# Two capacity-limited mixture-of-experts layers around an attention layer

A Trainium2 kernel in raw Bass, and a series of changes to it. Each change is traced through the code, then its result is given.

`build` runs `experts`, `attention`, `experts` again and `weighted_sum`, each in its own `nc.Block()`s, with the tokens held in `x` throughout. In `experts` the vector engine picks the top eight gates per token and builds one-hot tiles in four slots. The scalar and tensor engines sum those tiles into a PSUM bank, from which the vector engine makes the lists `take` and `put`, by which the gpsimd queue gathers token rows and scatters expert outputs to DRAM. The vector engine's steps are counted on `dv`, and the other engines wait for fixed counts of it; the one-hot slots are handed over by `dv`, `oh`, `oh_a` and `inv`. `weighted_sum` adds the weighted expert rows to `x`, even slices on the vector engine and odd ones through the scalar and tensor engines, and the sync queue stores each slice once its semaphore has the count.

## The inputs

The reference program's inputs, by name, type and shape:

~~~text
L0_attn_x: float32 [8, 256, 128]
L0_attn_w_qkv: float32 [3072, 128]
L0_attn_w_fproj: float32 [64, 32]
L0_attn_b_fproj: float32 [64]
L0_attn_w_out: float32 [128, 1024]
L0_attn_b_out: float32 [128]
L0_ffn_wg: float32 [64, 128]
L0_ffn_shared_w1: float32 [768, 128]
L0_ffn_shared_w2: float32 [128, 384]
L0_ffn_expert_w1: float32 [64, 768, 128]
L0_ffn_expert_w2: float32 [64, 128, 384]
~~~

## The kernel

This version passes the check below. Parts that the changes do not touch are left out, as marked.

~~~python
from contextlib import ExitStack
import numpy as np
import concourse.bass as bass
from concourse import mybir
F32 = mybir.dt.float32
BF16 = mybir.dt.bfloat16
I32 = mybir.dt.int32
U32 = mybir.dt.uint32
ALU = mybir.AluOpType
ACT = mybir.ActivationFunctionType
AX = mybir.AxisListType
P = 128
BATCH, SEQ, DIM = 8, 256, 128
TOKENS = BATCH * SEQ
TILES = TOKENS // P
TPB = SEQ // P
HEADS, DH, FREQS = 16, 64, 16
INNER = HEADS * DH
PAIRS = HEADS // 2
SCALE = DH ** -0.5
EXPERTS, TOPK, FFN, CAPACITY = 64, 8, 384, 160
FC = FFN // P
WCOLS = 2 * FFN + FC * DIM
PLACES = EXPERTS * CAPACITY
COLS = PLACES // P
GE = 4
GT = GE * CAPACITY // P
GW = GE * CAPACITY
STEP_GROUPS = 2
STEP_EXPERTS = STEP_GROUPS * GE
STEPS = EXPERTS // STEP_EXPERTS
BLK = 512
BLOCKS = TOKENS // BLK
TPBLK = BLK // P
YROWS = TOKENS * TOPK
YB = 2
RANK_CAP = 240.0
FAR = 32768.0
EPS_LN = 1e-5
# ... lines 40 to 43 left out
def experts(nc, x, wk, consts, w, ydram, xn_dram, ps, tag):
    wexp, shw, wg = w
    ident, iota_e, iota_p, iota_c, before, ones_bf, tokp1, zeros = consts
    with ExitStack() as ctx:
        def sb(name, shape, dt=F32):
            return ctx.enter_context(nc.sbuf_tensor(f"{tag}_{name}", shape, dt))
        def sem(name):
            return ctx.enter_context(nc.semaphore(f"{tag}_{name}"))
# ... lines 52 to 58 left out
        with ExitStack() as rctx:
            def rsb(name, shape, dt=F32):
                return rctx.enter_context(nc.sbuf_tensor(f"{tag}_{name}", shape, dt))
            def rsem(name):
                return rctx.enter_context(nc.semaphore(f"{tag}_{name}"))
# ... lines 64 to 116 left out
            LOGB = (0, 1, 6, 7)
            RANKB, TRB, HB, OB, INVB = 0, 2, 2, 6, 7
            OHB = 4
            OT = TILES // OHB
            QUARTERS = 4
            QC = TILES * TOPK // QUARTERS
            QUARTERS_AFTER = {3: (0, 1), 4: (2,), 5: (3,)}
            VARIANCE, LESS_MAX, GATES, CHOSEN, SUMMED, PLACED = 3, 6, 9, 12, 18, 36
            with nc.Block() as block:
                @block.sync
                def _(sp):
                    sp.dma_start(shsb[:, :], shw).then_inc(w_in, 16)
                    sp.dma_start(wgsb[:, :], wg).then_inc(w_in, 16)
                    for e in range(STEP_EXPERTS):
                        sp.dma_start(ring[:, e, :], wexp[e]).then_inc(w_landed[e], 16)
                    sp.wait_ge(normed, BLOCKS)
                    sp.dma_start(xn_dram.rearrange("(t p) d -> p t d", p=P), xn[:, :, :]).then_inc(xn_stored, 16)
                    y0 = ydram.rearrange("(c p r) d -> c p (r d)", p=P, r=TOPK)
                    for c in range(TILES):
                        sp.dma_start(y0[c], zeros[:, :]).then_inc(zeroed, 16)
                    sp.wait_ge(w_in, 32)
                @block.gpsimd
                def _(pool):
                    nc.gpsimd.memset(pexp[:, :], -0.5).then_inc(pconst, 1)
                    nc.gpsimd.memset(pre[:, :, 0:8, :], 0.0).then_inc(pconst, 1)
                    nc.gpsimd.iota(rowc[:, :, :].rearrange("p t k -> p (t k)"), [[1, TILES * TOPK]], base=0,
                                   channel_multiplier=0, allow_small_or_imprecise_dtypes=True).then_inc(pconst, 1)
                    pool.wait_ge(pconst, 1)
                    pool.wait_ge(dv, VARIANCE)
                    nc.gpsimd.tensor_tensor(st[:, 1, :], st[:, 0, :], pexp[:, :], ALU.pow).then_inc(rstd, 1)
                    for c in range(FC * BLOCKS):
                        b, f = c // FC, c % FC
                        pool.wait_ge(sh_c, c + 1)
                        nc.gpsimd.tensor_tensor(hid[:, b % 2, f, :], hid[:, b % 2, f, :], sil[:, c % 2, :],
                                                ALU.mult).then_inc(sh_a, 1)
                @block.vector
                def _(v):
                    n = [0]
                    def step(ins):
                        n[0] += 1
                        ins.then_inc(dv, 1)
                        v.wait_ge(dv, n[0])
                    def bc(ap, m):
                        return ap.unsqueeze(2).to_broadcast([P, TILES, m])
# ... lines 161 to 169 left out
                    for c in range(BLOCKS):
                        a = slice(c * TPBLK, (c + 1) * TPBLK)
                        nc.vector.tensor_tensor(xn[:, a, :], xn[:, a, :],
                                                st[:, 1, a].unsqueeze(2).to_broadcast([P, TPBLK, DIM]),
                                                ALU.mult).then_inc(normed, 1)
                    for c in range(0, BLOCKS, 2):
                        v.wait_ge(tps, c + 1)
# ... lines 177 to 186 left out
                            work[:, a, :], l, sm[:, 0, a].unsqueeze(2).to_broadcast([P, 8, EXPERTS]), ALU.subtract)
                    step(last)
                    v.wait_ge(exped, 1)
                    step(nc.vector.tensor_reduce(sm[:, 1, :], gate[:, :, :], AX.X, ALU.add))
                    step(nc.vector.reciprocal(sm[:, 2, :], sm[:, 1, :]))
                    step(nc.vector.tensor_tensor(gate[:, :, :], gate[:, :, :], bc(sm[:, 2, :], EXPERTS), ALU.mult))
                    assert n[0] == GATES
                    for t in range(TILES):
                        last = nc.vector.max(top[:, t, :], gate[:, t, :])
                    step(last)
                    for t in range(TILES):
                        last = nc.vector.max_index(topi[:, t, :], top[:, t, :], gate[:, t, :])
                    step(last)
                    step(nc.vector.tensor_copy(topf[:, :, :], topi[:, :, :]))
                    assert n[0] == CHOSEN
                    for t in range(TILES):
                        last = nc.vector.match_replace(work[:, t, :], top[:, t, :], gate[:, t, :], -1.0)
                    step(last)
                    step(nc.vector.tensor_scalar(pre[:, 0, 8:, :], work[:, :, :], 0.0, None, ALU.is_lt))
                    nc.vector.tensor_copy(mask[:, :, :], pre[:, 0, 8:, :])
                    v.wait_ge(pconst, 2)
                    for i, s in enumerate((1, 2, 4, 8)):
                        a, b = i % 2, (i + 1) % 2
                        step(nc.vector.tensor_tensor(pre[:, b, 8:, :], pre[:, a, 8:, :],
                                                     pre[:, a, 8 - s:8 - s + TILES, :], ALU.add))
                    assert n[0] == SUMMED
                    step(nc.vector.tensor_reduce(sm[:, 0, :], top[:, :, :], AX.X, ALU.add))
                    step(nc.vector.tensor_scalar(sm[:, 0, :], sm[:, 0, :], EPS_F32, None, ALU.max))
                    step(nc.vector.reciprocal(sm[:, 1, :], sm[:, 0, :]))
                    step(nc.vector.scalar_tensor_tensor(wk[:, :, :], top[:, :, :], 0.5, bc(sm[:, 1, :], TOPK),
                                                        ALU.mult, ALU.mult))
                    hv = hit[:, :, :, :].rearrange("p t k e -> p (t k) e")
# ... lines 219 to 243 left out
                                                 far[:, :, :].rearrange("p t k -> p (t k)"), ALU.add))
                    nc.vector.tensor_scalar(lo_i[:, 0, :], pli[:, :], P - 1, None, ALU.bitwise_and)
                    step(nc.vector.tensor_scalar(lo_i[:, 1, :], pli[:, :], 7, None, ALU.logical_shift_right))
                    step(nc.vector.tensor_copy(lo[:, :, :, :].rearrange("p a t k -> p a (t k)"), lo_i[:, :, :]))
                    v.wait_ge(pconst, 3)
                    base = n[0]
                    assert base == PLACED, base
                    with v.Fori(0, OT) as i:
                        for h in range(OHB):
                            t = OHB * i + h
                            v.wait_ge(inv, t + 1)
                            lo_t = lo[:, :, bass.ds(t, 1), :]
                            def bk(ap, m):
                                return ap.to_broadcast([P, m, TOPK])
                            nc.vector.tensor_tensor(oh_p[:, h, :, :], iota_p[:, :, :], bk(lo_t[:, 0, :, :], P),
                                                    ALU.is_equal)
                            nc.vector.tensor_tensor(oh_m[:, h, :, :], iota_c[:, :, :], bk(lo_t[:, 1, :, :], COLS),
                                                    ALU.is_equal).then_inc(dv, 1)
                            v.wait_ge(dv, base + t + 1)
                            nc.vector.tensor_tensor(oh_c[:, h, COLS:, :], oh_m[:, h, :, :],
                                                    bk(rowc[:, bass.ds(t, 1), :], COLS), ALU.mult).then_inc(oh, 1)
                    n[0] = base + TILES
                    v.wait_ge(inv, TILES + OHB)
                    step(nc.vector.tensor_copy(tf[:, 0:2, :].rearrange("p a c -> p (a c)"), ps[:, INVB, 0:2 * COLS]))
                    step(nc.vector.tensor_copy(ti[:, 0, :], tf[:, 1, :]))
                    nc.vector.tensor_scalar(ti[:, 1, :], ti[:, 0, :], 3, None, ALU.logical_shift_right)
                    step(nc.vector.tensor_scalar(ti[:, 2, :], ti[:, 0, :], TOPK - 1, None, ALU.bitwise_and))
                    step(nc.vector.tensor_copy(tf[:, 2:4, :], ti[:, 1:3, :]))
                    step(nc.vector.scalar_tensor_tensor(tf[:, 4, :], tf[:, 2, :], float(P), tf[:, 0, :],
                                                        ALU.mult, ALU.add))
                    step(nc.vector.tensor_scalar(tf[:, 4, :], tf[:, 4, :], -1.0, None, ALU.add))
                    nc.vector.tensor_scalar(take[:, :], tf[:, 4, :], 0.0, None, ALU.max)
                    step(nc.vector.scalar_tensor_tensor(tf[:, 5, :], tf[:, 4, :], float(TOPK), tf[:, 3, :],
                                                        ALU.mult, ALU.add))
                    step(nc.vector.tensor_scalar(tf[:, 4, :], tf[:, 0, :], 0.5, FAR, ALU.is_lt, ALU.mult))
                    step(nc.vector.tensor_tensor(put[:, :], tf[:, 5, :], tf[:, 4, :], ALU.add))
                RANKS_AT = 6
                @block.tensor
                def _(pe):
                    for t in range(TILES):
                        if t % 4 == 0:
                            pe.wait_ge(normed, t // 4 + 1)
                        mm = nc.tensor.transpose(ps[:, TRB + t // 4, (t % 4) * P:(t % 4 + 1) * P], xn[:, t, :],
                                                 ident[:, :])
                        if t % 4 == 3:
                            mm.then_inc(tps, 1)
                    pe.wait_ge(w_in, 32)
                    for t in range(TILES):
# ... lines 292 to 298 left out
                    def clear():
                        pe.wait_ge(dv, LESS_MAX)
                        nc.tensor.matmul(ps[:, INVB, 0:2 * COLS], zeros[:, 0:P // 2].bitcast(BF16),
                                         zeros[:, 0:COLS].bitcast(BF16), start=True, stop=True
                                         ).then_inc(inv, OHB)
                    def up(c):
                        b, f, h = c // FC, c % FC, c % 2
# ... lines 306 to 326 left out
                    def ranks():
                        pe.wait_ge(dv, SUMMED)
                        for t in range(TILES):
                            o = ps[:, RANKB + t // 8, (t % 8) * EXPERTS:(t % 8 + 1) * EXPERTS]
# ... lines 331 to 344 left out
                    with pe.Fori(0, OT) as i:
                        for h in range(OHB):
                            pe.wait_ge(oh, OHB * i + h + 1)
                            pe.wait_ge(oh_a, OHB * i + h + 1)
                            for k in range(TOPK):
                                mm = nc.tensor.matmul(ps[:, INVB, 0:2 * COLS], oh_p[:, h, :, k], oh_c[:, h, :, k],
                                                      start=False, stop=False, skip_group_check=True)
                            mm.then_inc(inv, 1)
                @block.scalar
                def _(act):
                    for c in range(1, BLOCKS, 2):
                        act.wait_ge(tps, c + 1)
                        nc.scalar.copy(xnT[:, c * BLK:(c + 1) * BLK], ps[:, TRB + c, :]).then_inc(tsa, 1)
                    act.wait_ge(dv, LESS_MAX)
                    nc.scalar.activation(gate[:, :, :], work[:, :, :], ACT.Exp).then_inc(exped, 1)
                    def repeat(q):
                        act.wait_ge(dv, CHOSEN)
                        nc.scalar.copy(
                            topr[:, :, :, :].rearrange("p t k e -> p (t k) e")[:, q * QC:(q + 1) * QC],
                            topf[:, :, :].rearrange("p t k -> p (t k)")[:, q * QC:(q + 1) * QC].unsqueeze(
                                2).to_broadcast([P, QC, EXPERTS])).then_inc(topr_in, 1)
                    def half_down(b):
                        act.wait_ge(sh_o, b + 1)
                        nc.scalar.mul(half_shared[:, b * 4:(b + 1) * 4, :].rearrange("p t d -> p (t d)"), ps[:, OB, :],
                                      0.5).then_inc(sh_x, 1)
                    for c in range(FC * BLOCKS):
                        b, f = c // FC, c % FC
                        act.wait_ge(sh_h, c + 1)
                        if c >= 2:
                            act.wait_ge(sh_a, c - 1)
                        nc.scalar.activation(sil[:, c % 2, :], ps[:, HB + 2 * (c % 2) + 1, :], ACT.Silu)
                        if b >= 2:
                            act.wait_ge(sh_o, b - 1)
                        nc.scalar.copy(hid[:, b % 2, f, :], ps[:, HB + 2 * (c % 2), :]).then_inc(sh_c, 1)
                        for q in QUARTERS_AFTER.get(c, ()):
                            repeat(q)
                        if c % FC == FC - 1 and b >= 1:
                            half_down(b - 1)
                    half_down(BLOCKS - 1)
                    with act.Fori(0, OT) as i:
                        for h in range(OHB):
                            act.wait_ge(dv, PLACED + OHB * i + h + 1)
                            nc.scalar.mul(oh_c[:, h, 0:COLS, :], oh_m[:, h, :, :], tokp1[:, 0:1]).then_inc(oh_a, 1)
        with ExitStack() as ectx:
            def esb(name, shape, dt=F32):
                return ectx.enter_context(nc.sbuf_tensor(f"{tag}_{name}", shape, dt))
            def esem(name):
                return ectx.enter_context(nc.semaphore(f"{tag}_{name}"))
            SG = STEP_GROUPS
# ... lines 394 to 415 left out
            XB, HB, OB, GB = 0, 2, 6, 7
            with nc.Block() as block:
                @block.sync
                def _(sp):
                    with sp.Fori(1, STEPS) as i:
                        for e in range(STEP_EXPERTS):
                            sp.wait_ge(ob, STEP_EXPERTS * (i - 1) + e + 1)
                            sp.dma_start(ring[:, e, :], wexp[bass.ds(STEP_EXPERTS * i + e, 1), :, :].rearrange(
                                "e p c -> (e p) c")).then_inc(w_landed[e], 16)
                @block.gpsimd
                def _(pool):
                    def gather(i, g):
                        G = SG * i + g
                        after(pool, xg_t, G - 1)
                        pool.wait_ge(xn_stored, 16)
                        nc.gpsimd.tensor_copy(tk[:, g, :], take[:, bass.ds(G * GT, GT)]).then_inc(tk_in, 1)
                        pool.wait_ge(tk_in, G + 1)
                        pool.sem_inc(passed, 1)
                        for s in range(GT):
                            nc.gpsimd.indirect_dma_start(
                                xg[:, g, s, :], None, xn_dram, bass.IndirectOffsetOnAxis(tk[:, g, s:s + 1], 0),
                                bounds_check=TOKENS - 1, oob_is_err=False).then_inc(got[g], 16)
                    def scatter(i, g):
                        G = SG * i + g
                        after(pool, sent[g], 16 * GT * i)
                        pool.wait_ge(zeroed, 16 * TILES)
                        nc.gpsimd.tensor_copy(pt[:, g, :], put[:, bass.ds(G * GT, GT)]).then_inc(pt_in, 1)
                        pool.wait_ge(pt_in, G + 1)
                        pool.wait_ge(og_s, 2 * G + 2)
                        pool.sem_inc(passed, 1)
                        for s in range(GT):
                            nc.gpsimd.indirect_dma_start(
                                ydram, bass.IndirectOffsetOnAxis(pt[:, g, s:s + 1], 0), og[:, g, s, :], None,
                                bounds_check=YROWS - 1, oob_is_err=False).then_inc(sent[g], 16)
                    for g in range(SG):
                        gather(0, g)
                    for g in range(SG):
                        gather(1, g)
                    for g in range(SG):
                        scatter(0, g)
                        gather(2, g)
                    with pool.Fori(3, STEPS) as i:
                        for g in range(SG):
                            scatter(i - 2, g)
                            gather(i, g)
                    for i in (STEPS - 2, STEPS - 1):
                        for g in range(SG):
                            scatter(i, g)
                    for g in range(SG):
                        pool.wait_ge(sent[g], 16 * GT * STEPS)
                @block.tensor
                def _(pe):
                    def turn_in(i, g):
                        G = SG * i + g
# ... lines 470 to 489 left out
                    def down(i, e):
                        E = STEP_EXPERTS * i + e
# ... lines 492 to 499 left out
                    def turn_out(i, g, part):
                        G = SG * i + g
# ... lines 502 to 507 left out
                    def step(i, first, last):
                        for e in range(STEP_EXPERTS):
                            g, r = e // GE, e % GE
                            if r == 2 and not (last and g == SG - 1):
                                turn_in(*((i, g + 1) if g < SG - 1 else (i + 1, 0)))
                            if e < STEP_EXPERTS - 1:
                                up(i, e + 1)
                            elif not last:
                                up(i + 1, 0)
                            down(i, e)
                            if r in (0, 1) and not (first and g == 0):
                                turn_out(*((i, g - 1) if g else (i - 1, SG - 1)), r)
# ... lines 520 to 529 left out
                def _(act):
                    def group_in(i, g):
                        G = SG * i + g
# ... lines 533 to 536 left out
                    def silu(i, e):
                        E = STEP_EXPERTS * i + e
# ... lines 539 to 542 left out
                    def group_out(i, g, part):
                        G = SG * i + g
# ... lines 545 to 548 left out
                        nc.scalar.copy(og[:, g, a:b, :].rearrange("p s d -> p (s d)"),
                                       ps[:, GB, 0:(b - a) * P]).then_inc(og_s, 1)
                    def step(i, first, last):
                        for e in range(STEP_EXPERTS):
                            g, r = e // GE, e % GE
                            if r == 2 and not (last and g == SG - 1):
                                group_in(*((i, g + 1) if g < SG - 1 else (i + 1, 0)))
                            if e < STEP_EXPERTS - 1:
                                silu(i, e + 1)
                            elif not last:
                                silu(i + 1, 0)
                            if r in (0, 1) and not (first and g == 0):
                                group_out(*((i, g - 1) if g else (i - 1, SG - 1)), r)
# ... lines 562 to 571 left out
                def _(v):
                    nc.vector.tensor_tensor(x[:, :, :], x[:, :, :], half_shared[:, :, :], ALU.add)
                    def product(i, e):
                        E = STEP_EXPERTS * i + e
                        v.wait_ge(sl, E + 1)
                        after(v, ob, E - 1)
                        nc.vector.tensor_tensor(hid[:, e % 2, :], sil[:, e % 2, :],
                                                ps[:, HB + 2 * (e % 2), 0:FC * CAPACITY], ALU.mult).then_inc(ac, 1)
                    def output(i, e):
                        g, E = e // GE, STEP_EXPERTS * i + e
                        v.wait_ge(ob, E + 1)
                        if e % GE == 0:
                            after(v, og_t, 2 * (SG * i + g - 1))
                        a = (e % GE) * CAPACITY
                        nc.vector.tensor_copy(oT[:, g, a:a + CAPACITY], ps[:, OB, 0:CAPACITY]).then_inc(os_, 1)
                    def step(i, first, last):
                        for e in range(STEP_EXPERTS):
                            if e < STEP_EXPERTS - 1:
                                product(i, e + 1)
                            elif not last:
                                product(i + 1, 0)
                            output(i, e)
                    product(0, 0)
                    step(0, True, False)
                    step(1, False, False)
                    with v.Fori(2, STEPS - 1) as i:
                        step(i, False, False)
                    step(STEPS - 1, False, True)
def weighted_sum(nc, x, wk, ident, ydram, out_dram, ps):
    with ExitStack() as ctx:
        QS = TILES // YB
        yt = ctx.enter_context(nc.sbuf_tensor("ws_yt", [P, TILES, TOPK * DIM], F32))
        z = ctx.enter_context(nc.sbuf_tensor("ws_z", [P, 2, TOPK, YB, DIM], F32))
        y_in = [ctx.enter_context(nc.semaphore(f"ws_y_in{q}")) for q in range(QS)]
        summed = ctx.enter_context(nc.semaphore("ws_summed"))
        scaled = ctx.enter_context(nc.semaphore("ws_scaled"))
        psum = ctx.enter_context(nc.semaphore("ws_psum"))
        joined = ctx.enter_context(nc.semaphore("ws_joined"))
        stored = ctx.enter_context(nc.semaphore("ws_stored"))
        ysrc = ydram.rearrange("(c p r) d -> p c (r d)", p=P, r=TOPK)
        dst = out_dram.rearrange("(t p) d -> p t d", p=P)
        with nc.Block() as block:
            @block.sync
            def _(sp):
                for q in range(QS):
                    sp.dma_start(yt[:, q * YB:(q + 1) * YB, :], ysrc[:, q * YB:(q + 1) * YB, :]).then_inc(y_in[q], 16)
                for q in range(QS):
                    if q % 2 == 0:
                        sp.wait_ge(summed, TOPK * (q // 2 + 1))
                    else:
                        sp.wait_ge(joined, q // 2 + 1)
                    sp.dma_start(dst[:, q * YB:(q + 1) * YB, :], x[:, q * YB:(q + 1) * YB, :]).then_inc(stored, 16)
                sp.wait_ge(stored, 16 * QS)
            @block.vector
            def _(v):
                def join(m):
                    q = 2 * m + 1
                    v.wait_ge(psum, m + 1)
                    xs = x[:, q * YB:(q + 1) * YB, :]
                    nc.vector.tensor_tensor(xs, xs, ps[:, m % 2, 0:YB * DIM].rearrange("p (t d) -> p t d", t=YB),
                                            ALU.add).then_inc(joined, 1)
                n = 0
                for m in range(QS // 2):
                    q = 2 * m
                    v.wait_ge(y_in[q], 16)
                    for k in range(TOPK):
                        if k:
                            v.wait_ge(summed, n)
                        for t in range(q * YB, (q + 1) * YB):
                            last = nc.vector.scalar_tensor_tensor(
                                x[:, t, :], yt[:, t, k * DIM:(k + 1) * DIM], wk[:, t, k:k + 1], x[:, t, :],
                                ALU.mult, ALU.add)
                        n += 1
                        last.then_inc(summed, 1)
                    if m:
                        join(m - 1)
                join(QS // 2 - 1)
            @block.scalar
            def _(act):
                for m in range(QS // 2):
                    q = 2 * m + 1
                    act.wait_ge(y_in[q], 16)
                    if m >= 2:
                        act.wait_ge(psum, m - 1)
                    for k in range(TOPK):
                        for j in range(YB):
                            t = q * YB + j
                            last = nc.scalar.mul(z[:, m % 2, k, j, :], yt[:, t, k * DIM:(k + 1) * DIM],
                                                 wk[:, t, k:k + 1])
                        last.then_inc(scaled, 1)
            @block.tensor
            def _(pe):
                for m in range(QS // 2):
                    if m >= 2:
                        pe.wait_ge(joined, m - 1)
                    for k in range(TOPK):
                        pe.wait_ge(scaled, TOPK * m + k + 1)
                        mm = nc.tensor.matmul(ps[:, m % 2, 0:YB * DIM], ident[:, :],
                                              z[:, m % 2, k, :, :].rearrange("p t d -> p (t d)"),
                                              start=(k == 0), stop=(k == TOPK - 1))
                    mm.then_inc(psum, 1)
def attention(nc, x, wk, ydram, attn_w, consts, ps):
    wqkv, wout, wf, bf, bo, tabs, four = attn_w
    ident = consts[0]
    with ExitStack() as ctx:
        def sb(name, shape, dt=F32):
            return ctx.enter_context(nc.sbuf_tensor(f"at_{name}", shape, dt))
        def sem(name):
            return ctx.enter_context(nc.semaphore(f"at_{name}"))
        QKW = 2 * P
# ... lines 682 to 703 left out
        nmax = sb("nmax", [P, 2, 2, TPB])
        rsum = sb("rsum", [P, 2, 2, TPB])
        rinv = sb("rinv", [P, 2, 2, TPB])
        prob = sb("prob", [P, 2, 2, TPB, SEQ])
        pT = sb("pT", [P, 2, TPB, SEQ])
        oT = sb("oTh", [P, PAIRS, SEQ])
        passed, passed_v = sem("passed"), sem("passed_v")
        loaded, fe, fs, const = sem("loaded"), sem("fe"), sem("fs"), sem("const")
        y_in, summed = sem("y_in"), sem("summed")
        bn, agg, var, rstd = sem("bn"), sem("agg"), sem("var"), sem("rstd")
        xnd, biased, xt = sem("xnd"), sem("biased"), sem("xt")
        xc, xx = sem("xc"), sem("xx")
        qk, vp = sem("qk"), sem("vp")
# ... lines 717 to 724 left out
        QB, VB, TB, SB, PB, OB = 0, 1, 2, 3, 5, 7
        AHEAD = 3
        def pair(b, p, ahead):
            return (b, p + ahead) if p + ahead < PAIRS else (b + 1, p + ahead - PAIRS)
        def earlier(b, p, back):
            return (b, p - back) if p >= back else (b - 1, p - back + PAIRS)
        def there(b, p, back, first, last):
            return not (first and p - back < 0) and not (last and p - back >= PAIRS)
        LN_STATS, LN_MEAN, LN_APPLY, LN_BIAS = 0, 1, 2, 3
        LN_TURN = 3
        LOADS = 8
        with nc.Block() as block:
            @block.sync
            def _(sp):
                ysrc = ydram.rearrange("(c p r) d -> p c (r d)", p=P, r=TOPK)
                for b in range(BATCH):
                    ts = slice(TPB * b, TPB * (b + 1))
                    sp.dma_start(yt[:, ts, :], ysrc[:, ts, :]).then_inc(y_in, 16)
                    sp.wait_ge(y_in, 16 * (b + 1))
            @block.gpsimd
            def _(pool):
                nc.gpsimd.memset(pexp[:, :], -0.5).then_inc(const, 1)
                pool.wait_ge(const, 1)
                nc.gpsimd.memset(kT[:, :, :, :], 0.0).then_inc(z, 1)
                def load_cur(b):
                    after(pool, vp, PAIRS * b)
                    pool.wait_ge(xx, b + 1)
                    pool.sem_inc(passed, 1)
                    nc.gpsimd.tensor_copy(xcur[:, :], xnext[:, :]).then_inc(xc, 1)
                def root(b):
                    pool.wait_ge(var, b + 1)
                    nc.gpsimd.tensor_tensor(st[:, 1, :], st[:, 0, :], pexp[:, :], ALU.pow).then_inc(rstd, 1)
                def add(b, p):
                    u = PAIRS * b + p
                    if isinstance(u, int) and u == 0:
                        pool.wait_ge(fs, 2)
                    pool.wait_ge(rope, u + 1)
                    nc.gpsimd.tensor_tensor(m1[:, p % 2, :], m1[:, p % 2, :], m2[:, p % 2, :],
                                            ALU.add).then_inc(fadd, 1)
                    pool.wait_ge(fadd, u + 1)
                    nc.gpsimd.tensor_tensor(m1[:, p % 2, :], m1[:, p % 2, :],
                                            fenc[:, :, :].rearrange("p t c -> p (t c)"), ALU.add).then_inc(msum, 1)
                def batch(b, last):
                    for p in range(PAIRS):
                        if there(b, p, -2, False, last):
                            add(*pair(b, p, 2))
                        if p == LN_MEAN and not last:
                            root(b + 1)
                        if p == PAIRS - AHEAD and not last:
                            load_cur(b + 1)
                root(0)
                load_cur(0)
                add(0, 0)
                add(0, 1)
                batch(0, False)
                with pool.Fori(1, BATCH - 1) as b:
                    batch(b, False)
                batch(BATCH - 1, True)
            @block.tensor
            def _(pe):
                def qkv(b, p, xs, turned=None):
                    u = PAIRS * b + p
                    after(pe, rope, u)
# ... lines 788 to 897 left out
            def _(v):
                def rotate(b, p):
# ... lines 900 to 905 left out
                    nc.vector.tensor_tensor(
                        m2[:, p % 2, :].rearrange("p (h s i) -> p h s i", h=4 * TPB, s=2), q[:, :, ::-1, :],
                        sin[:, :, :].rearrange("p t (h s i) -> p (t h) s i", h=4, s=2), ALU.mult).then_inc(rope, 1)
                def maximum(b, p, h):
                    u = PAIRS * b + p
                    v.wait_ge(sc, 2 * u + h + 1)
                    nc.vector.tensor_reduce(nmax[:, p % 2, h, :], ps[:, SB + h, :].rearrange("p (t k) -> p t k", t=TPB),
                                            AX.X, ALU.max, negate=True).then_inc(mx, 1)
                def normalise(b, p, h):
                    u = PAIRS * b + p
                    v.wait_ge(ex, 2 * u + h + 1)
                    nc.vector.reciprocal(rinv[:, p % 2, h, :], rsum[:, p % 2, h, :]).then_inc(rc, 1)
                    v.wait_ge(rc, 2 * u + h + 1)
                    for t in range(TPB):
                        mm = nc.vector.tensor_scalar(prob[:, p % 2, h, t, :], prob[:, p % 2, h, t, :],
                                                     rinv[:, p % 2, h, t:t + 1], None, ALU.mult)
                    mm.then_inc(pn, 1)
                def choice(b, k):
                    if k == 0:
                        v.wait_ge(y_in, 16 * (b + 1))
                    after(v, summed, TOPK * b + k)
                    for j in range(TPB):
                        t = bass.ds(TPB * b + j, 1)
                        mm = nc.vector.scalar_tensor_tensor(
                            x[:, t, :], yt[:, t, k * DIM:(k + 1) * DIM],
                            wk[:, t, k:k + 1].rearrange("p a b -> p (a b)"), x[:, t, :], ALU.mult, ALU.add)
                    mm.then_inc(summed, 1)
                def stats(b):
                    v.wait_ge(summed, TOPK * (b + 1))
                    for j in range(TPB):
                        mm = nc.vector.bn_stats(bst[:, j, :], x[:, bass.ds(TPB * b + j, 1), :].rearrange(
                            "p a d -> p (a d)"))
                    mm.then_inc(bn, 1)
                def mean(b):
                    v.wait_ge(bn, b + 1)
                    v.sem_inc(passed_v, 1)
                    for j in range(TPB):
                        mm = nc.vector.bn_aggr(mv[:, j, :], bst[:, j, :])
                    mm.then_inc(agg, 1)
                    v.wait_ge(agg, b + 1)
                    nc.vector.tensor_scalar(st[:, 0, :], mv[:, :, 1], EPS_LN, None, ALU.add).then_inc(var, 1)
                def apply(b):
                    v.wait_ge(rstd, b + 1)
# ... lines 949 to 954 left out
                def bias(b):
                    v.wait_ge(xnd, b + 1)
                    xs = x[:, bass.ds(TPB * b, TPB), :]
                    nc.vector.tensor_tensor(xs, xs, bo_sb[:, :].unsqueeze(1).to_broadcast([P, TPB, DIM]),
                                            ALU.add).then_inc(biased, 1)
                def residual(b):
                    v.wait_ge(biased, b + 1)
                    v.wait_ge(op, b + 1)
                    xs = x[:, bass.ds(TPB * b, TPB), :]
                    nc.vector.tensor_tensor(xs, ps[:, OB, 0:SEQ].rearrange("p (t d) -> p t d", t=TPB), xs,
                                            ALU.add).then_inc(res, 1)
                def batch(b, first, last, more):
                    for p in range(PAIRS):
                        maximum(b, p, 0)
                        if there(b, p, -2, first, last):
                            rotate(*pair(b, p, 2))
                        maximum(b, p, 1)
                        if more:
                            choice(b + 2, p)
                        if not last:
                            if p == LN_STATS:
                                stats(b + 1)
                            if p == LN_MEAN:
                                mean(b + 1)
                            if p == LN_APPLY:
                                apply(b + 1)
                            if p == LN_BIAS:
                                bias(b + 1)
                        normalise(b, p, 0)
                        normalise(b, p, 1)
                        if p == 1 and not first:
                            residual(b - 1)
                for k in range(TOPK):
                    choice(0, k)
                stats(0)
                mean(0)
                for k in range(TOPK // 2):
                    choice(1, k)
# ... lines 993 to 999 left out
                v.wait_ge(fs, 1)
                nc.vector.tensor_scalar(fenc[:, :, 0:P], fenc[:, :, 0:P], SCALE, None, ALU.mult).then_inc(fs, 1)
                for k in range(TOPK // 2, TOPK):
                    choice(1, k)
# ... lines 1004 to 1012 left out
            def _(act):
# ... lines 1014 to 1047 left out
                def take_o(b, p):
# ... lines 1049 to 1052 left out
                    nc.scalar.copy(oT[:, p, :], ps[:, OB, 0:SEQ]).then_inc(oev, 1)
                def batch(b, first, last):
                    for p in range(PAIRS):
                        if there(b, p, 2, first, last):
# ... lines 1057 to 1085 left out
def build(nc, t, out):
    with ExitStack() as ctx:
        def sb(name, shape, dt=F32):
            return ctx.enter_context(nc.sbuf_tensor(name, shape, dt))
        ps = ctx.enter_context(nc.psum_tensor("ps", [P, 8, BLK], F32))
# ... lines 1091 to 1099 left out
        xn_dram = nc.dram_tensor("xn_rows", [TOKENS, DIM], F32, kind="Internal").ap()
        y_dram = [nc.dram_tensor(f"y_rows{i}", [YROWS, DIM], F32, kind="Internal").ap() for i in range(2)]
        x_in = ctx.enter_context(nc.semaphore("x_in"))
        c0 = ctx.enter_context(nc.semaphore("c0"))
        with nc.Block() as block:
            @block.sync
            def _(sp):
                sp.dma_start(x[:, :, :], t["x"].rearrange("(t p) d -> p t d", p=P)).then_inc(x_in, 16)
                sp.wait_ge(x_in, 16)
            @block.vector
            def _(v):
                nc.vector.memset(zeros[:, :], 0.0)
                nc.vector.memset(ones_bf[:, :], 1.0)
            @block.gpsimd
            def _(pool):
                nc.gpsimd.memset(ident[:, :], 1.0).then_inc(c0, 1)
                nc.gpsimd.memset(before[:, :], 1.0).then_inc(c0, 1)
                nc.gpsimd.iota(iota_e[:, :], [[1, EXPERTS]], base=0, channel_multiplier=0,
                               allow_small_or_imprecise_dtypes=True)
                nc.gpsimd.iota(iota_p[:, :, :], [[1, P], [0, TOPK]], base=0, channel_multiplier=0,
                               allow_small_or_imprecise_dtypes=True)
                nc.gpsimd.iota(iota_c[:, :, :], [[1, COLS], [0, TOPK]], base=0, channel_multiplier=0,
                               allow_small_or_imprecise_dtypes=True)
                nc.gpsimd.iota(tokp1[:, :], [[0, 1]], base=1, channel_multiplier=1,
                               allow_small_or_imprecise_dtypes=True)
                pool.wait_ge(c0, 2)
                nc.gpsimd.affine_select(out=ident[:, :], in_=ident[:, :], compare_op=ALU.is_equal, fill=0.0, base=0,
                                        pattern=[[-1, P]], channel_multiplier=1)
                nc.gpsimd.affine_select(out=before[:, :], in_=before[:, :], compare_op=ALU.is_gt, fill=0.0, base=0,
                                        pattern=[[1, P]], channel_multiplier=-1)
        consts = (ident, iota_e, iota_p, iota_c, before, ones_bf, tokp1, zeros)
        fw = (t["wexp"], t["shw"], t["wg"])
        wk = sb("wk", [P, TILES, TOPK])
        experts(nc, x, wk, consts, fw, y_dram[0], xn_dram, ps, "f1")
        attention(nc, x, wk, y_dram[0],
                  (t["wqkv"], t["wout"], t["wf"], t["bf"], t["bo"], (t["cos"], t["sin"]), t["four"]), consts, ps)
        experts(nc, x, wk, consts, fw, y_dram[1], xn_dram, ps, "f2")
        weighted_sum(nc, x, wk, ident, y_dram[1], out, ps)
def tables():
    pos = np.arange(SEQ, dtype=np.float32)[:, None]
    freqs = np.float32(10000.0) ** (-np.arange(0, DH, 2, dtype=np.float32) / np.float32(DH))
    ang = np.repeat(pos * freqs.astype(np.float32), 2, axis=1)
    sin, cos = np.sin(ang), np.cos(ang)
    sign = np.where(np.arange(DH) < DH // 2, -1.0, 1.0).astype(np.float32)
# ... lines 1144 to 1149 left out
def kernel(L0_attn_x, L0_attn_w_qkv, L0_attn_w_fproj, L0_attn_b_fproj, L0_attn_w_out, L0_attn_b_out, L0_ffn_wg,
           L0_ffn_shared_w1, L0_ffn_shared_w2, L0_ffn_expert_w1, L0_ffn_expert_w2):
    import concourse.bacc as bacc
    from concourse.bass_utils import run_bass_kernel_spmd
    def joined(w1, w2):
        a = np.asarray(w1).transpose(0, 2, 1)
        b = np.asarray(w2).transpose(0, 2, 1).reshape(-1, FC, P, DIM).transpose(0, 2, 1, 3).reshape(-1, P, FC * DIM)
# ... lines 1157 to 1174 left out
    t = {n: nc.dram_tensor(f"in_{n}", a.shape, mybir.dt.from_np(a.dtype), kind="ExternalInput").ap()
         for n, a in arrays.items()}
    out = nc.dram_tensor("out", [TOKENS, DIM], F32, kind="ExternalOutput").ap()
# ... lines 1178 to 1181 left out
~~~

## The check

Each version is built for the chip and then run in the instruction-level simulator with its race detector on. The run must end, and the outputs must be finite and agree with the reference within bounds. A version can fail by a data race (a PSUM bank conflict among them), a semaphore race, a deadlock, NaN or inf, wrong values, a read of memory that it has not written, or a refusal by the build. The simulator fills memory that was never written with NaN and refuses most reads of bytes that still belong to an earlier tile.

## Change 1, to the kernel above

~~~diff
--- before.py
+++ after.py
@@ -190,7 +190,6 @@
                     step(nc.vector.tensor_reduce(sm[:, 1, :], gate[:, :, :], AX.X, ALU.add))
                     step(nc.vector.reciprocal(sm[:, 2, :], sm[:, 1, :]))
                     step(nc.vector.tensor_tensor(gate[:, :, :], gate[:, :, :], bc(sm[:, 2, :], EXPERTS), ALU.mult))
-                    assert n[0] == GATES
                     for t in range(TILES):
                         last = nc.vector.max(top[:, t, :], gate[:, t, :])
                     step(last)
@@ -198,7 +197,6 @@
                         last = nc.vector.max_index(topi[:, t, :], top[:, t, :], gate[:, t, :])
                     step(last)
                     step(nc.vector.tensor_copy(topf[:, :, :], topi[:, :, :]))
-                    assert n[0] == CHOSEN
                     for t in range(TILES):
                         last = nc.vector.match_replace(work[:, t, :], top[:, t, :], gate[:, t, :], -1.0)
                     step(last)
@@ -209,7 +207,6 @@
                         a, b = i % 2, (i + 1) % 2
                         step(nc.vector.tensor_tensor(pre[:, b, 8:, :], pre[:, a, 8:, :],
                                                      pre[:, a, 8 - s:8 - s + TILES, :], ALU.add))
-                    assert n[0] == SUMMED
                     step(nc.vector.tensor_reduce(sm[:, 0, :], top[:, :, :], AX.X, ALU.add))
                     step(nc.vector.tensor_scalar(sm[:, 0, :], sm[:, 0, :], EPS_F32, None, ALU.max))
                     step(nc.vector.reciprocal(sm[:, 1, :], sm[:, 0, :]))
@@ -247,10 +244,9 @@
                     step(nc.vector.tensor_copy(lo[:, :, :, :].rearrange("p a t k -> p a (t k)"), lo_i[:, :, :]))
                     v.wait_ge(pconst, 3)
                     base = n[0]
-                    assert base == PLACED, base
                     with v.Fori(0, OT) as i:
-                        for h in range(OHB):
-                            t = OHB * i + h
+                        for h in range(2):
+                            t = 2 * i + h
                             v.wait_ge(inv, t + 1)
                             lo_t = lo[:, :, bass.ds(t, 1), :]
                             def bk(ap, m):
@@ -597,42 +593,27 @@
                     with v.Fori(2, STEPS - 1) as i:
                         step(i, False, False)
                     step(STEPS - 1, False, True)
-def weighted_sum(nc, x, wk, ident, ydram, out_dram, ps):
+def weighted_sum(nc, x, wk, ydram, out_dram):
     with ExitStack() as ctx:
-        QS = TILES // YB
         yt = ctx.enter_context(nc.sbuf_tensor("ws_yt", [P, TILES, TOPK * DIM], F32))
-        z = ctx.enter_context(nc.sbuf_tensor("ws_z", [P, 2, TOPK, YB, DIM], F32))
-        y_in = [ctx.enter_context(nc.semaphore(f"ws_y_in{q}")) for q in range(QS)]
+        y_in = [ctx.enter_context(nc.semaphore(f"ws_y_in{q}")) for q in range(TILES // YB)]
         summed = ctx.enter_context(nc.semaphore("ws_summed"))
-        scaled = ctx.enter_context(nc.semaphore("ws_scaled"))
-        psum = ctx.enter_context(nc.semaphore("ws_psum"))
-        joined = ctx.enter_context(nc.semaphore("ws_joined"))
         stored = ctx.enter_context(nc.semaphore("ws_stored"))
         ysrc = ydram.rearrange("(c p r) d -> p c (r d)", p=P, r=TOPK)
         dst = out_dram.rearrange("(t p) d -> p t d", p=P)
         with nc.Block() as block:
             @block.sync
             def _(sp):
-                for q in range(QS):
+                for q in range(TILES // YB):
                     sp.dma_start(yt[:, q * YB:(q + 1) * YB, :], ysrc[:, q * YB:(q + 1) * YB, :]).then_inc(y_in[q], 16)
-                for q in range(QS):
-                    if q % 2 == 0:
-                        sp.wait_ge(summed, TOPK * (q // 2 + 1))
-                    else:
-                        sp.wait_ge(joined, q // 2 + 1)
+                for q in range(TILES // YB):
+                    sp.wait_ge(summed, TOPK * (q + 1))
                     sp.dma_start(dst[:, q * YB:(q + 1) * YB, :], x[:, q * YB:(q + 1) * YB, :]).then_inc(stored, 16)
-                sp.wait_ge(stored, 16 * QS)
+                sp.wait_ge(stored, 16 * (TILES // YB))
             @block.vector
             def _(v):
-                def join(m):
-                    q = 2 * m + 1
-                    v.wait_ge(psum, m + 1)
-                    xs = x[:, q * YB:(q + 1) * YB, :]
-                    nc.vector.tensor_tensor(xs, xs, ps[:, m % 2, 0:YB * DIM].rearrange("p (t d) -> p t d", t=YB),
-                                            ALU.add).then_inc(joined, 1)
                 n = 0
-                for m in range(QS // 2):
-                    q = 2 * m
+                for q in range(TILES // YB):
                     v.wait_ge(y_in[q], 16)
                     for k in range(TOPK):
                         if k:
@@ -643,33 +624,6 @@
                                 ALU.mult, ALU.add)
                         n += 1
                         last.then_inc(summed, 1)
-                    if m:
-                        join(m - 1)
-                join(QS // 2 - 1)
-            @block.scalar
-            def _(act):
-                for m in range(QS // 2):
-                    q = 2 * m + 1
-                    act.wait_ge(y_in[q], 16)
-                    if m >= 2:
-                        act.wait_ge(psum, m - 1)
-                    for k in range(TOPK):
-                        for j in range(YB):
-                            t = q * YB + j
-                            last = nc.scalar.mul(z[:, m % 2, k, j, :], yt[:, t, k * DIM:(k + 1) * DIM],
-                                                 wk[:, t, k:k + 1])
-                        last.then_inc(scaled, 1)
-            @block.tensor
-            def _(pe):
-                for m in range(QS // 2):
-                    if m >= 2:
-                        pe.wait_ge(joined, m - 1)
-                    for k in range(TOPK):
-                        pe.wait_ge(scaled, TOPK * m + k + 1)
-                        mm = nc.tensor.matmul(ps[:, m % 2, 0:YB * DIM], ident[:, :],
-                                              z[:, m % 2, k, :, :].rearrange("p t d -> p (t d)"),
-                                              start=(k == 0), stop=(k == TOPK - 1))
-                    mm.then_inc(psum, 1)
 def attention(nc, x, wk, ydram, attn_w, consts, ps):
     wqkv, wout, wf, bf, bo, tabs, four = attn_w
     ident = consts[0]
@@ -1134,7 +1088,7 @@
         attention(nc, x, wk, y_dram[0],
                   (t["wqkv"], t["wout"], t["wf"], t["bf"], t["bo"], (t["cos"], t["sin"]), t["four"]), consts, ps)
         experts(nc, x, wk, consts, fw, y_dram[1], xn_dram, ps, "f2")
-        weighted_sum(nc, x, wk, ident, y_dram[1], out, ps)
+        weighted_sum(nc, x, wk, y_dram[1], out)
 def tables():
     pos = np.arange(SEQ, dtype=np.float32)[:, None]
     freqs = np.float32(10000.0) ** (-np.arange(0, DH, 2, dtype=np.float32) / np.float32(DH))
~~~

The change drops four asserts on the vector step count, makes the vector one-hot loop handle two tiles per pass of `Fori(0, OT)`, and moves all of `weighted_sum` onto the vector engine. Two things are to be checked: whether each store in `weighted_sum` waits for a `summed` count that covers its slice of `x`, and whether the loop raises `oh` and `dv` as far as the tensor and scalar loops wait.

`weighted_sum` now has one adder. The vector engine walks `q` from 0 to 7 and raises `summed` once per choice, on the second of the slice's two tiles; the Trainium skill's PSUM page calls its queue strict FIFO. After slice `q` the count is 8·(q + 1), the `TOPK * (q + 1)` each store waits for, so every store is covered.

The one-hot loop takes `t = 2 * i + h`, so tile 2 reuses slot 0. `clear` adds `OHB`, 4, to `inv`, and `v.wait_ge(inv, t + 1)` passes for tiles 0 to 3 before any one-hot matmul. Tile 2 overwrites `oh_m[:, 0, :, :]` without waiting for tile 0's readers. The scalar engine's first `nc.scalar.mul` reads that slot once `dv` is 37, which covers tile 0's write but not tile 2's. That write and that read are unordered: a data race on `oh_m`.

The loop also ends after 8 tiles, leaving `oh` at 8 against 16 and `dv` at 44 against 52. Those shortages come later, since the race needs only tiles 0 and 2.

Verdict: it fails with a data race.

Result: the version failed with a data race.

~~~text
RaceCondition: Single-core race (core 0)
READ(f1_oh_m) without proper synchronization with prior op WRITE(f1_oh_m) which is DVE instruction #134, but this READ is only synchronized with DVE instructions through #128.
Prior Instruction I-338 : DVE TensorTensor out=[dt.bfloat16@f1_oh_m_set:[[2560, 128], [1, 640]]] in=[dt.bfloat16@iota_c_set:[[640, 128], [1, 640]], dt.bfloat16@f1_lo_set:R[DVE_tmp_343][[256, 128], [0, 80], [1, 8]]] op=AluOpType.is_equal  update:S[f1_dv]++1
Current Instruction I-708 : ACT Activation wait:S[f1_dv]>=R[Activation_tmp_705] out=[dt.bfloat16@f1_oh_c_set:[[5120, 128], [1, 640]]] in=[dt.bfloat16@f1_oh_m_set:[[2560, 128], [1, 640]], 0, dt.float32@tokp1_set:[[1, 128], [1, 1]], 0] func=ActivationFunctionType.Identity  update:S[f1_oh_a]++1
~~~

## Change 2, to the kernel above

~~~diff
--- before.py
+++ after.py
@@ -597,42 +597,27 @@
                     with v.Fori(2, STEPS - 1) as i:
                         step(i, False, False)
                     step(STEPS - 1, False, True)
-def weighted_sum(nc, x, wk, ident, ydram, out_dram, ps):
+def weighted_sum(nc, x, wk, ydram, out_dram):
     with ExitStack() as ctx:
-        QS = TILES // YB
         yt = ctx.enter_context(nc.sbuf_tensor("ws_yt", [P, TILES, TOPK * DIM], F32))
-        z = ctx.enter_context(nc.sbuf_tensor("ws_z", [P, 2, TOPK, YB, DIM], F32))
-        y_in = [ctx.enter_context(nc.semaphore(f"ws_y_in{q}")) for q in range(QS)]
+        y_in = [ctx.enter_context(nc.semaphore(f"ws_y_in{q}")) for q in range(TILES // YB)]
         summed = ctx.enter_context(nc.semaphore("ws_summed"))
-        scaled = ctx.enter_context(nc.semaphore("ws_scaled"))
-        psum = ctx.enter_context(nc.semaphore("ws_psum"))
-        joined = ctx.enter_context(nc.semaphore("ws_joined"))
         stored = ctx.enter_context(nc.semaphore("ws_stored"))
         ysrc = ydram.rearrange("(c p r) d -> p c (r d)", p=P, r=TOPK)
         dst = out_dram.rearrange("(t p) d -> p t d", p=P)
         with nc.Block() as block:
             @block.sync
             def _(sp):
-                for q in range(QS):
+                for q in range(TILES // YB):
                     sp.dma_start(yt[:, q * YB:(q + 1) * YB, :], ysrc[:, q * YB:(q + 1) * YB, :]).then_inc(y_in[q], 16)
-                for q in range(QS):
-                    if q % 2 == 0:
-                        sp.wait_ge(summed, TOPK * (q // 2 + 1))
-                    else:
-                        sp.wait_ge(joined, q // 2 + 1)
+                for q in range(TILES // YB):
+                    sp.wait_ge(summed, TOPK * (q + 1))
                     sp.dma_start(dst[:, q * YB:(q + 1) * YB, :], x[:, q * YB:(q + 1) * YB, :]).then_inc(stored, 16)
-                sp.wait_ge(stored, 16 * QS)
+                sp.wait_ge(stored, 16 * (TILES // YB))
             @block.vector
             def _(v):
-                def join(m):
-                    q = 2 * m + 1
-                    v.wait_ge(psum, m + 1)
-                    xs = x[:, q * YB:(q + 1) * YB, :]
-                    nc.vector.tensor_tensor(xs, xs, ps[:, m % 2, 0:YB * DIM].rearrange("p (t d) -> p t d", t=YB),
-                                            ALU.add).then_inc(joined, 1)
                 n = 0
-                for m in range(QS // 2):
-                    q = 2 * m
+                for q in range(TILES // YB):
                     v.wait_ge(y_in[q], 16)
                     for k in range(TOPK):
                         if k:
@@ -643,33 +628,6 @@
                                 ALU.mult, ALU.add)
                         n += 1
                         last.then_inc(summed, 1)
-                    if m:
-                        join(m - 1)
-                join(QS // 2 - 1)
-            @block.scalar
-            def _(act):
-                for m in range(QS // 2):
-                    q = 2 * m + 1
-                    act.wait_ge(y_in[q], 16)
-                    if m >= 2:
-                        act.wait_ge(psum, m - 1)
-                    for k in range(TOPK):
-                        for j in range(YB):
-                            t = q * YB + j
-                            last = nc.scalar.mul(z[:, m % 2, k, j, :], yt[:, t, k * DIM:(k + 1) * DIM],
-                                                 wk[:, t, k:k + 1])
-                        last.then_inc(scaled, 1)
-            @block.tensor
-            def _(pe):
-                for m in range(QS // 2):
-                    if m >= 2:
-                        pe.wait_ge(joined, m - 1)
-                    for k in range(TOPK):
-                        pe.wait_ge(scaled, TOPK * m + k + 1)
-                        mm = nc.tensor.matmul(ps[:, m % 2, 0:YB * DIM], ident[:, :],
-                                              z[:, m % 2, k, :, :].rearrange("p t d -> p (t d)"),
-                                              start=(k == 0), stop=(k == TOPK - 1))
-                    mm.then_inc(psum, 1)
 def attention(nc, x, wk, ydram, attn_w, consts, ps):
     wqkv, wout, wf, bf, bo, tabs, four = attn_w
     ident = consts[0]
@@ -1134,7 +1092,7 @@
         attention(nc, x, wk, y_dram[0],
                   (t["wqkv"], t["wout"], t["wf"], t["bf"], t["bo"], (t["cos"], t["sin"]), t["four"]), consts, ps)
         experts(nc, x, wk, consts, fw, y_dram[1], xn_dram, ps, "f2")
-        weighted_sum(nc, x, wk, ident, y_dram[1], out, ps)
+        weighted_sum(nc, x, wk, y_dram[1], out)
 def tables():
     pos = np.arange(SEQ, dtype=np.float32)[:, None]
     freqs = np.float32(10000.0) ** (-np.arange(0, DH, 2, dtype=np.float32) / np.float32(DH))
~~~

The change makes the vector engine add every slice in `weighted_sum`, removing the scalar and tensor blocks, `join`, `z` and their semaphores. Two things are to be checked: whether `summed` at `TOPK * (q + 1)` means that all choices of slice `q` are in `x` before its store, and whether each addition to a row of `x` is ordered after the one before it by the waits on `summed`.

Only the vector block raises `summed`. For each `q` from 0 to 7 it waits for `y_in[q]`, a semaphore of that slice alone, then makes eight passes over tiles 2q and 2q + 1 and attaches one increment to the second tile's instruction. The Trainium skill states that the VectorE queue is strict FIFO, so the first tile's addition is covered too. The count 8·(q + 1) needs all eight choices of slice `q`, and `sp.wait_ge(summed, TOPK * (q + 1))` asks for exactly that. Later passes touch other tiles, so the store reads finished rows. The last wait is 16 · 8 = 128 on `stored`, matching eight stores.

Before choice `k` of slice `q`, `n` is 8q + k. For `k` of 1 to 7, `v.wait_ge(summed, n)` therefore waits for choice `k - 1` of the same rows, so each addition reads the previous sum. At `k` of 0 the rows were last written in an earlier block, an order on which the kernel above also relies for its even slices. Nothing that remains waits on `scaled`, `psum` or `joined`, and the call matches the shorter signature.

Verdict: it passes the check.

Result: the version passed the check.

## Change 3, on top of change 2

~~~diff
--- before.py
+++ after.py
@@ -260,10 +260,12 @@
                             nc.vector.tensor_tensor(oh_m[:, h, :, :], iota_c[:, :, :], bk(lo_t[:, 1, :, :], COLS),
                                                     ALU.is_equal).then_inc(dv, 1)
                             v.wait_ge(dv, base + t + 1)
+                            nc.vector.tensor_tensor(oh_c[:, h, 0:COLS, :], oh_m[:, h, :, :],
+                                                    tokp1[:, :].unsqueeze(1).to_broadcast([P, COLS, TOPK]), ALU.mult)
                             nc.vector.tensor_tensor(oh_c[:, h, COLS:, :], oh_m[:, h, :, :],
                                                     bk(rowc[:, bass.ds(t, 1), :], COLS), ALU.mult).then_inc(oh, 1)
                     n[0] = base + TILES
-                    v.wait_ge(inv, TILES + OHB)
+                    v.wait_ge(inv, TILES + 2)
                     step(nc.vector.tensor_copy(tf[:, 0:2, :].rearrange("p a c -> p (a c)"), ps[:, INVB, 0:2 * COLS]))
                     step(nc.vector.tensor_copy(ti[:, 0, :], tf[:, 1, :]))
                     nc.vector.tensor_scalar(ti[:, 1, :], ti[:, 0, :], 3, None, ALU.logical_shift_right)
@@ -277,12 +279,14 @@
                                                         ALU.mult, ALU.add))
                     step(nc.vector.tensor_scalar(tf[:, 4, :], tf[:, 0, :], 0.5, FAR, ALU.is_lt, ALU.mult))
                     step(nc.vector.tensor_tensor(put[:, :], tf[:, 5, :], tf[:, 4, :], ALU.add))
+                SUMMED = 20
                 RANKS_AT = 6
                 @block.tensor
                 def _(pe):
+                    nc.tensor.matmul(ps[:, INVB, 0:2 * COLS], zeros[:, 0:P // 2].bitcast(BF16),
+                                     zeros[:, 0:COLS].bitcast(BF16), start=True, stop=True).then_inc(inv, 2)
+                    pe.wait_ge(dv, 6)
                     for t in range(TILES):
-                        if t % 4 == 0:
-                            pe.wait_ge(normed, t // 4 + 1)
                         mm = nc.tensor.transpose(ps[:, TRB + t // 4, (t % 4) * P:(t % 4 + 1) * P], xn[:, t, :],
                                                  ident[:, :])
                         if t % 4 == 3:
~~~

The change adds a vector write of `oh_c[:, h, 0:COLS, :]`, an early clearing matmul that adds 2 to `inv`, a new `SUMMED`, and one wait on `dv` in place of the transposes' waits on `normed`. Two things are to be checked: whether each `oh_c` slot has ordered writers and is refilled only after its matmuls under the `inv` counts, and whether `dv` reaches 6 without needing `tps`.

The vector engine writes `oh_c[:, h, 0:COLS, :]` after `dv` reaches `base + t + 1`; the scalar loop still writes the same columns at the same count, and neither waits for the other. `inv` gets 2 from the early matmul and 4 from `clear`, so tile 4, needing 5, can refill slot 0 before tile 0's matmuls. This place is broken, yet the loop lies behind 36 vector steps.

Before that loop `dv` is raised by `step`. `assert n[0] == GATES` fixes 9 after the three steps that follow `v.wait_ge(exped, 1)`, so the sixth is the `step(last)` after the subtraction into `work`. In program order it stands behind `v.wait_ge(tps, c + 1)`, which needs 1 at once.

`tps` is raised by every fourth transpose, and `pe.wait_ge(dv, 6)` now stands before the first. The vector engine, with `dv` no higher than 5, waits for `tps`; the tensor engine waits for `dv`. The scalar engine waits for `tps` at 2, so `sh_c` stays 0 and gpsimd stops there. The circle closes in a deadlock, before any one-hot slot is used.

Verdict: it deadlocks.

Result: the version deadlocked.

~~~text
DeadlockException: Deadlock detected!
simulate(): machine quiescent with 63 timeline(s) still parked — deadlock:
  core 0 I-124: parked on SemWait { wait: SyncWait { sync_type: semaphore, id: 123, ant_name: Some("f1_sh_c"), wait_mode: sem_ge_imm, wait_value: Some(1), wait_reg: None }, receive_overhead_ns: 35 }
  core 0 I-126: parked on DeviceAcquire { device: Engine { engine: Pool, component: WAIT_STAGE }, role: OTHER, parts: DeviceParts { mask: 65535, mode: 0 } }
  core 0 I-128: parked on DeviceAcquire { device: Engine { engine: Pool, component: WAIT_STAGE }, role: OTHER, parts: DeviceParts { mask: 65535, mode: 0 } }
  core 0 I-130: parked on DeviceAcquire { device: Engine { engine: Pool, component: WAIT_STAGE }, role: OTHER, parts: DeviceParts { mask: 65535, mode: 0 } }
[cut]
~~~

## Change 4, on top of change 2

~~~diff
--- before.py
+++ after.py
@@ -247,10 +247,9 @@
                     step(nc.vector.tensor_copy(lo[:, :, :, :].rearrange("p a t k -> p a (t k)"), lo_i[:, :, :]))
                     v.wait_ge(pconst, 3)
                     base = n[0]
-                    assert base == PLACED, base
                     with v.Fori(0, OT) as i:
-                        for h in range(OHB):
-                            t = OHB * i + h
+                        for h in range(2):
+                            t = 2 * i + h
                             v.wait_ge(inv, t + 1)
                             lo_t = lo[:, :, bass.ds(t, 1), :]
                             def bk(ap, m):
@@ -260,10 +259,12 @@
                             nc.vector.tensor_tensor(oh_m[:, h, :, :], iota_c[:, :, :], bk(lo_t[:, 1, :, :], COLS),
                                                     ALU.is_equal).then_inc(dv, 1)
                             v.wait_ge(dv, base + t + 1)
+                            nc.vector.tensor_tensor(oh_c[:, h, 0:COLS, :], oh_m[:, h, :, :],
+                                                    tokp1[:, :].unsqueeze(1).to_broadcast([P, COLS, TOPK]), ALU.mult)
                             nc.vector.tensor_tensor(oh_c[:, h, COLS:, :], oh_m[:, h, :, :],
                                                     bk(rowc[:, bass.ds(t, 1), :], COLS), ALU.mult).then_inc(oh, 1)
                     n[0] = base + TILES
-                    v.wait_ge(inv, TILES + OHB)
+                    v.wait_ge(inv, TILES + 2)
                     step(nc.vector.tensor_copy(tf[:, 0:2, :].rearrange("p a c -> p (a c)"), ps[:, INVB, 0:2 * COLS]))
                     step(nc.vector.tensor_copy(ti[:, 0, :], tf[:, 1, :]))
                     nc.vector.tensor_scalar(ti[:, 1, :], ti[:, 0, :], 3, None, ALU.logical_shift_right)
@@ -277,6 +278,7 @@
                                                         ALU.mult, ALU.add))
                     step(nc.vector.tensor_scalar(tf[:, 4, :], tf[:, 0, :], 0.5, FAR, ALU.is_lt, ALU.mult))
                     step(nc.vector.tensor_tensor(put[:, :], tf[:, 5, :], tf[:, 4, :], ALU.add))
+                SUMMED = 20
                 RANKS_AT = 6
                 @block.tensor
                 def _(pe):
~~~

The change makes the vector one-hot loop handle two tiles per pass, has it also write `oh_c[:, h, 0:COLS, :]`, waits for `inv` at `TILES + 2`, and sets `SUMMED` to 20. Two things are to be checked: whether the vector's writes to `oh_c` are ordered against the scalar engine's on the same slot, and whether the loop covers every tile for which the tensor loop waits on `oh`.

Columns `0:COLS` of an `oh_c` slot have two writers: the new vector `tensor_tensor` and the scalar loop's `nc.scalar.mul`. Both start once `dv` counts the tile's `oh_m` write, and neither waits for the other. The two writes are unordered.

The loop makes 4 passes of 2 tiles, so `oh` stops at 8 while the tensor loop waits up to 16. `inv` can reach at most 4 + 8 = 12 against `TILES + 2`, 18. These waits cannot be met, but they lie beyond tile 7.

Slot 0 fails sooner. With `t = 2 * i + h`, tile 2 goes back to slot 0, and its `v.wait_ge(inv, t + 1)` needs 3, already supplied by the 4 that `clear` adds. So tile 2 overwrites `oh_m[:, 0, :, :]` with no wait for tile 0's readers. The scalar engine's first multiplication reads that slot for tile 0 after `dv` reaches 37, a count that does not include tile 2's write. That instruction reads its `oh_m` input before it writes `oh_c`, so with the vector engine already at tile 2 the data race on `oh_m` is met first, ahead of the double write.

Verdict: it fails with a data race.

Result: the version failed with a data race.

~~~text
RaceCondition: Single-core race (core 0)
READ(f1_oh_m) without proper synchronization with prior op WRITE(f1_oh_m) which is DVE instruction #136, but this READ is only synchronized with DVE instructions through #128.
Prior Instruction I-338 : DVE TensorTensor out=[dt.bfloat16@f1_oh_m_set:[[2560, 128], [1, 640]]] in=[dt.bfloat16@iota_c_set:[[640, 128], [1, 640]], dt.bfloat16@f1_lo_set:R[DVE_tmp_343][[256, 128], [0, 80], [1, 8]]] op=AluOpType.is_equal  update:S[f1_dv]++1
Current Instruction I-710 : ACT Activation wait:S[f1_dv]>=R[Activation_tmp_707] out=[dt.bfloat16@f1_oh_c_set:[[5120, 128], [1, 640]]] in=[dt.bfloat16@f1_oh_m_set:[[2560, 128], [1, 640]], 0, dt.float32@tokp1_set:[[1, 128], [1, 1]], 0] func=ActivationFunctionType.Identity  update:S[f1_oh_a]++1
~~~
